# A change to a kernel

A Trainium2 kernel in raw Bass. Each change is traced through the code before it is run; then its result is given, and at the end why.

## The inputs

From the reference program:

~~~python
kernel_name = 'mk_perceiver_d2_seqx_r2_989c77'
~~~

The reference program's inputs, by name, type and shape:

~~~text
x: float32 [1, 512, 512]
ctx_1024: float32 [1, 8192, 512]
L0_xattn_W_Q: float32 [512, 512]
L0_xattn_b_Q: float32 [512]
L0_xattn_W_K: float32 [512, 512]
L0_xattn_b_K: float32 [512]
L0_xattn_W_V: float32 [512, 512]
L0_xattn_b_V: float32 [512]
L0_xattn_W_O: float32 [512, 512]
L0_xattn_b_O: float32 [512]
L0_attn_W_in: float32 [512, 512]
L0_attn_Kx: float32 [256, 1, 3]
L0_attn_Kz: float32 [256, 1, 3]
L0_attn_W_xproj: float32 [48, 256]
L0_attn_W_dt: float32 [256, 32]
L0_attn_b_dt: float32 [256]
L0_attn_A_log: float32 [256, 8]
L0_attn_D: float32 [256]
L0_attn_W_out: float32 [512, 512]
L0_ffn_wg: float32 [512, 8]
L0_ffn_W1: float32 [8, 512, 2048]
L0_ffn_b1: float32 [8, 2048]
L0_ffn_W2: float32 [8, 2048, 512]
L0_ffn_b2: float32 [8, 512]
L1_xattn_in_proj_weight: float32 [1536, 512]
L1_xattn_in_proj_bias: float32 [1536]
L1_xattn_out_w: float32 [512, 512]
L1_xattn_out_b: float32 [512]
L1_attn_Wq: float32 [512, 512]
L1_attn_Wk: float32 [512, 512]
L1_attn_Wv: float32 [512, 512]
L1_attn_Wb: float32 [512, 4]
L1_attn_conv_q: float32 [4, 512]
L1_attn_conv_k: float32 [4, 512]
L1_attn_conv_v: float32 [4, 512]
L1_attn_g_rms: float32 [128]
L1_attn_Wo: float32 [512, 512]
L1_attn_ln_g: float32 [512]
L1_attn_ln_b: float32 [512]
L1_ffn_router_w: float32 [8, 512]
L1_ffn_router_b: float32 [8]
L1_ffn_gate_w: float32 [8, 2048, 512]
L1_ffn_up_w: float32 [8, 2048, 512]
L1_ffn_down_w: float32 [8, 512, 2048]
~~~

## The kernel

This version passes the check below. Parts that the changes do not touch are left out, as marked.

~~~python
from contextlib import ExitStack
import concourse.bass as bass
from concourse import mybir
F32 = mybir.dt.float32
F32R = mybir.dt.float32r
I32 = mybir.dt.int32
U32 = mybir.dt.uint32
ALU = mybir.AluOpType
ACT = mybir.ActivationFunctionType
X = mybir.AxisListType.X
P = 128
TOK, D = 512, 512
TT, KD = TOK // P, D // P
# ... lines 14 to 17 left out
HEADS, DH = 16, 32
EPS = 1e-5
INNER, DSTATE, DTRANK = 256, 8, 32
DHEADS = 4
# ... lines 22 to 32 left out
    def up(self):
        self.total += self.unit
        return self.sem, self.unit
    def at(self, n):
        assert n > 0
        return self.sem, self.base + n * self.unit
# ... lines 39 to 41 left out
class Core:
# ... lines 43 to 46 left out
        self.psum = ctx.enter_context(nc.psum_tensor("psum", [P, 8, 512], F32))
        self.bank = [self.psum[:, b, :] for b in range(8)]
# ... lines 49 to 56 left out
    def signals(self, stage, names):
        return [self.semaphore(stage, n) for n in names.split()]
# ... lines 59 to 63 left out
        for engine in (self.pe, self.act, self.dve, self.pool, self.sp):
# ... lines 65 to 72 left out
class ProjectContext:
# ... lines 74 to 79 left out
    BESIDE = {"statistics": 9, "root": 10, "rows": 12, "turn": 16, "columns": 17, "query": (24, 28, 32, 36),
# ... lines 81 to 84 left out
        self.c, self.A, self.S, self.x, self.const, self.attention = c, A, S, x, const, attention
    def run(self):
        c, a = self.c, self.attention
        with ExitStack() as st:
# ... lines 89 to 94 left out
            self.nothing = c.sb(st, "nothing", [P, D], side="right")
            self.vrow = c.sb(st, "vrow", [P, HEADS, CHUNK // P, DH], side="right")
            self.w_high, self.w_low, self.ctx_high, self.ctx_low = c.signals(st, "w_high w_low ctx_high ctx_low")
            self.k_made, self.v_made, self.k_high, self.k_low, self.v_copied = c.signals(st, "k_made v_made k_high k_low v_copied")
            self.w_in = c.landings(st, "w_in_0 w_in_1 w_in_2 w_in_3")
            self.ctx_in, self.bias_in, self.x_in = c.landings(st, "ctx_in bias_in x_in")
            self.zeroed, = c.signals(st, "zeroed")
# ... lines 102 to 122 left out
        A, S, a = self.A, self.S, self.attention
# ... lines 124 to 182 left out
        w, cparts, bank, a = self.w, self.cparts, self.c.bank, self.attention
# ... lines 184 to 216 left out
    def on_act(self, act):
# ... lines 218 to 233 left out
        def beside(i):
            if i == self.BESIDE["root"]:
                a.norm.root_on_act(act)
            if i == self.BESIDE["columns"]:
# ... lines 238 to 246 left out
        for m in range(self.CHUNKS):
# ... lines 248 to 250 left out
            for b in range(KD):
# ... lines 252 to 255 left out
                act.activation(self.kparts[:, b, 0, :], self.c.bank[self.K_BANK + b % 2], ACT.Identity, bias=self.bk[:, l, b:b + 1]).then_inc(*self.k_high.up())
# ... lines 257 to 269 left out
    def on_dve(self, dve):
# ... lines 271 to 275 left out
        def beside(i):
# ... lines 277 to 279 left out
            if i == self.BESIDE["rows"]:
# ... lines 281 to 313 left out
class LateValues:
    ROOM, TILES, PRODUCTS = 4, CHUNK // P, 3 * KD
    def __init__(self, c, S, st, late, banks):
        self.c, self.S, self.late, self.banks = c, S, late, [c.bank[b] for b in banks]
# ... lines 318 to 321 left out
        self.made, self.copied = c.signals(st, "late_made late_copied")
    def hold_weights(self, st, side="left"):
        self.rows = self.c.sb(st, f"late_rows{self.late[0]}", [P, 2, HEADS, self.TILES, DH], side=side)
        self.w = self.c.sb(st, f"late_w{self.late[0]}", [P, 2, KD, D], F32R, side=side)
    def hold_context(self, st, side="left"):
# ... lines 327 to 334 left out
    def store(self, sp, i):
        sp.wait_ge(*self.copied.at((i + 1) * self.TILES))
        sp.dma_start(values_of_chunk(self.S, 1, ProjectContext.LATE[self.late[0] + i]), self.rows[:, i % 2].rearrange("p h t d -> p h (t d)")).then_inc(*self.out[i % 2].up())
# ... lines 338 to 351 left out
    def on_act(self, act, u):
# ... lines 353 to 356 left out
        act.copy(self.rows[:, i % 2, :, t, :], self.banks[u % 2].rearrange("p (h d) -> p h d", h=HEADS)).then_inc(*self.copied.up())
class Normalize:
    def __init__(self, c, st, x, name, banks=range(KD), left=True):
        self.c, self.x, self.left = c, x, left
        self.taken = 0 if left else TT
        self.rows = c.sb(st, name + "_rows", [P, TT, D])
        self.cols = c.sb(st, name + "_cols", [P, KD, TOK])
# ... lines 364 to 367 left out
        self.stat, self.root, self.row, self.turned, self.col = c.signals(st, f"{name}_stat {name}_root {name}_row {name}_turned {name}_col")
# ... lines 369 to 371 left out
    def statistics_on_dve(self, dve):
# ... lines 373 to 380 left out
        dve.tensor_scalar(self.std[:, :, 0], self.mv[:, :, 1], EPS, None, ALU.add).then_inc(*self.stat.up())
    def rows_on_dve(self, dve):
        dve.wait_ge(*self.root.at(1))
        dve.reciprocal(self.std[:, :, 0], self.std[:, :, 1]).then_inc(*self.stat.up())
        dve.wait_ge(*self.stat.at(self.taken + TT + 2))
        for t in range(TT):
            dve.tensor_scalar(self.rows[:, t, :], self.x[:, t, :], self.mv[:, t, 0:1], self.std[:, t, 0:1], ALU.subtract, ALU.mult).then_inc(*self.row.up())
# ... lines 388 to 390 left out
    def root_on_act(self, act):
        act.wait_ge(*self.stat.at(self.taken + TT + 1))
        act.activation(self.std[:, :, 1], self.std[:, :, 0], ACT.Sqrt).then_inc(*self.root.up())
    def columns_on_act(self, act):
        for t in range(TT):
            act.wait_ge(*self.turned.at(t + 1))
            act.copy(self.cols[:, :, t * P:(t + 1) * P], self.banks[t].rearrange("p (k n) -> p k n", k=KD)).then_inc(*self.col.up())
    def on_pe(self, pe):
        for t in range(TT):
            pe.wait_ge(*self.row.at(t + 1))
            for k in range(KD):
                last = pe.transpose(self.banks[t][:, k * P:(k + 1) * P], self.rows[:, t, k * P:(k + 1) * P], self.c.ident[:])
# ... lines 403 to 409 left out
class CrossAttention:
# ... lines 411 to 426 left out
    def __init__(self, c, A, S, x, l, late=None):
        self.c, self.A, self.S, self.x, self.l, self.late = c, A, S, x, l, late
# ... lines 429 to 445 left out
    def hold(self, st):
# ... lines 447 to 463 left out
        self.q_made, self.q_f, self.q_high, self.q_low = c.signals(st, "q_made q_f q_high q_low")
        self.first, self.first_read, self.columns, self.negated, self.ones_row = c.signals(st, "first_scores first_read maxima_columns maxima_negated ones_row")
# ... lines 466 to 469 left out
        self.norm = Normalize(c, st, self.x, f"ln_a{l}", banks, left=l == 1)
# ... lines 471 to 497 left out
    def run(self):
        c, l = self.c, self.l
        with ExitStack() as st:
# ... lines 501 to 510 left out
            self.rows = c.sb(st, f"head_rows{l}", [P, TT, D])
            self.at = c.sb(st, f"heads{l}", [P, KD, TOK])
            self.wo_in, = c.landings(st, "wo_in")
            self.second, self.second_half, self.exp, self.half = c.signals(st, "second_scores second_half exp_done exp_half")
            self.sum_pool, self.sum_dve, self.weighed, self.taken = c.signals(st, "sum_by_pool sum_by_dve block_weighed partial_taken")
            self.folded, self.inverse, self.finished, self.biased = c.signals(st, "head_folded total_inverse head_finished head_biased")
            self.at_turned, self.at_copied, self.out_made, self.out_added = c.signals(st, "at_turned at_copied out_made out_added")
# ... lines 518 to 525 left out
        for at, which in ((0, 0), (1, 1), (2, 0)):
# ... lines 527 to 531 left out
        for at, which in ((0, 0), (1, 0), (2, 1)):
# ... lines 533 to 565 left out
    def query_on_pe(self, pe, b):
# ... lines 567 to 569 left out
        linear_t(pe, self.q_banks[b], self.wq, self.norm.cols, b).then_inc(*self.q_made.up())
# ... lines 571 to 587 left out
    def ones_on_act(self, act, s, part):
        act.copy(self.ks[s][part][3 * DH:self.KROWS, :], self.c.ones[3 * DH:self.KROWS, 0:1].to_broadcast([1, self.PART])).then_inc(*self.ones_row.up())
# ... lines 590 to 624 left out
        part, at = divmod(keys, self.PART)
# ... lines 626 to 632 left out
    def first_on_dve(self, dve, k):
# ... lines 634 to 636 left out
        if i == self.UNITS - 1:
            dve.wait_ge(*self.first_read.at(k + 1))
            dve.tensor_reduce(self.col_max[:], self.maxima[:, h % 2], X, ALU.max).then_inc(*self.columns.up())
            if h > 1:
                dve.wait_ge(*self.row_in[h % 2].at(TT * (h // 2)))
            dve.wait_ge(*self.columns.at(h + 1))
            dve.tensor_scalar(self.neg_max[:, h % 2, :], self.col_max[:], -1.0, None, ALU.mult).then_inc(*self.negated.up())
    def on_pe(self, pe):
        c, ks, qs, vs, pt, bank = self.c, self.ks, self.qs, self.vs, self.pt, self.c.bank
# ... lines 646 to 709 left out
        def turn_heads(k):
            pe.wait_ge(*self.biased.at((k + 1) * HEADS // KD))
            b = k if k < self.EARLY_OUT else self.SECOND_BANK + 1
            for t in range(TT):
                last = pe.transpose(bank[b][:, t * P:(t + 1) * P], self.rows[:, t, k * P:(k + 1) * P], c.ident[:])
# ... lines 715 to 789 left out
    def on_dve(self, dve):
        bank = self.c.bank
        def finish_head(h):
            folded = bank[self.OUT_BANK][:, 0:TT * (DH + 1)].rearrange("p (t d) -> p t d", t=TT)
            dve.wait_ge(*self.folded.at(h + 1))
            dve.reciprocal(self.total[:, :, None], folded[:, :, DH:DH + 1]).then_inc(*self.inverse.up())
            dve.wait_ge(*self.inverse.at(h + 1))
            rows = self.rows[:, :, h * DH:(h + 1) * DH]
            dve.tensor_tensor(rows, folded[:, :, 0:DH], self.total[:, :, None].to_broadcast([P, TT, DH]), ALU.mult).then_inc(*self.finished.up())
# ... lines 799 to 801 left out
            dve.tensor_tensor(rows, rows, self.bv[:, None, h * DH:(h + 1) * DH].to_broadcast([P, TT, DH]), ALU.add).then_inc(*self.biased.up())
# ... lines 803 to 833 left out
class SelectiveScan:
# ... lines 835 to 838 left out
        self.c, self.A, self.S, self.x = c, A, S, x
    def run(self):
        c, CB = self.c, self.CB
        with ExitStack() as st:
# ... lines 843 to 848 left out
            self.summed = c.sb(st, "conv_sum", [P, KD, TOK])
# ... lines 850 to 865 left out
            self.edge, self.h_made, self.h_copied, self.tap, self.silued = c.signals(st, "edge h_made h_copied conv_tap silued")
            self.proj_made, self.dt_copied, self.bc_done, self.dt_made = c.signals(st, "proj_made dt_copied bc_done dt_made")
            self.soft_in, self.soft_abs, self.soft_act, self.soft_out, self.clipped = c.signals(st, "soft_in soft_abs soft_act soft_out clipped")
            self.decayed, = c.signals(st, "decayed")
            self.bc_out, self.term_in = c.landings(st, "bc_out_0 bc_out_1"), c.landings(st, "term_in_0 term_in_1")
            self.step, self.scanned, self.weighed, self.added = c.signals(st, "scan_step scanned state_weighed state_added")
            self.y_made, self.out_made, self.x_added = c.signals(st, "y_made scan_out_made scan_x_added")
# ... lines 873 to 903 left out
    def on_pe(self, pe):
        c, CB, bank = self.c, self.CB, self.c.bank
# ... lines 906 to 908 left out
        for b in range(KD):
            linear_t(pe, bank[b], self.w_in, self.norm.cols, b).then_inc(*self.h_made.up())
        pe.wait_ge(*self.chan_in.at(2))
        pe.wait_ge(*self.silued.at(CB))
# ... lines 913 to 929 left out
        pe.wait_ge(*self.silued.at(KD))
# ... lines 931 to 942 left out
    def on_act(self, act):
        c, CB, bank = self.c, self.CB, self.c.bank
        self.norm.on_act(act)
        def silu(b):
            act.wait_ge(*self.tap.at((b + 1) * self.TAPS))
            act.activation(self.conv[:, b, :], self.summed[:, b, :], ACT.Silu).then_inc(*self.silued.up())
# ... lines 949 to 957 left out
        for which in range(2):
            act.activation(self.bc[:, which, :], bank[5 + which][0:DSTATE, :], ACT.Tanh, scale=(-1.0, 1.0)[which]).then_inc(*self.bc_done.up())
        act.wait_ge(*self.soft_abs.at(1))
        act.activation(self.soft_tmp[:], self.soft_tmp[:], ACT.Exp, scale=-1.0).then_inc(*self.soft_act.up())
        act.wait_ge(*self.soft_act.at(1))
        act.activation(self.soft_tmp[:], self.soft_tmp[:], ACT.Ln, bias=1.0).then_inc(*self.soft_act.up())
        def decays(i):
            if i >= self.RING:
                act.wait_ge(*self.scanned.at(i - self.RING + 1))
            act.activation(self.decay[:, i % self.RING, :], self.delta[i % CB], ACT.Exp, scale=self.rate[:, i % CB, i // CB:i // CB + 1]).then_inc(*self.decayed.up())
# ... lines 968 to 972 left out
    def on_dve(self, dve):
        c, CB, bank, chan = self.c, self.CB, self.c.bank, self.chan
# ... lines 975 to 980 left out
        for b in range(KD):
            dve.wait_ge(*self.h_copied.at(b + 1))
            dve.tensor_scalar(self.summed[:, b, :], self.padded[:, b, 0:TOK], chan[:, b, 0:1], None, ALU.mult).then_inc(*self.tap.up())
            for j in range(1, self.TAPS):
                dve.wait_ge(*self.tap.at(self.TAPS * b + j))
                dve.scalar_tensor_tensor(self.summed[:, b, :], self.padded[:, b, j:j + TOK], chan[:, b, j:j + 1], self.summed[:, b, :], ALU.mult, ALU.add).then_inc(*self.tap.up())
# ... lines 987 to 1005 left out
        dve.wait_ge(*self.silued.at(KD))
# ... lines 1007 to 1029 left out
class Router:
    def __init__(self, c, st, l, norm, wr, br):
        n = f"route{l}_"
        self.c, self.norm, self.wr, self.br = c, norm, wr, br
# ... lines 1034 to 1040 left out
        self.scored, self.logit, self.top, self.indexed, self.hot_made = c.signals(st, f"{n}scored {n}logit {n}top {n}indexed {n}hot")
        self.chosen_made, self.counted, self.rank_made = c.signals(st, f"{n}chosen {n}counted {n}rank")
    def scores_on_pe(self, pe):
        pe.wait_ge(*self.norm.col.at(KD))
        for t in range(TT):
            for k in range(KD):
                last = pe.matmul(self.c.bank[4][:, t * EXPERTS:(t + 1) * EXPERTS], self.norm.cols[:, k, t * P:(t + 1) * P], self.wr[:, k, :], start=k == 0, stop=k == KD - 1)
# ... lines 1048 to 1057 left out
    def best_on_dve(self, dve):
# ... lines 1059 to 1069 left out
        dve.tensor_tensor(self.hot[:], self.c.iota[:, None, None, 0:EXPERTS].to_broadcast([P, TT, 2, EXPERTS]),
                          self.indexf[:, :, 0:2, None].to_broadcast([P, TT, 2, EXPERTS]), ALU.is_equal).then_inc(*self.hot_made.up())
# ... lines 1072 to 1077 left out
class Experts:
# ... lines 1079 to 1081 left out
    def __init__(self, c, A, S, x, l, out=None):
        self.c, self.A, self.S, self.x, self.l, self.out = c, A, S, x, l, out
# ... lines 1084 to 1087 left out
    def run(self):
        c, l = self.c, self.l
        with ExitStack() as st:
# ... lines 1091 to 1127 left out
            self.zeroed, self.plan, self.exped, self.slot_made, self.rows_known = c.signals(st, "zeroed plan exped slot_made rows_known")
            self.high, self.low = c.signals(st, "piece_high piece_low")
            self.x_turned, self.xg_high, self.xg_low = c.signals(st, "x_turned xg_high xg_low")
            self.used, self.silu, self.h_done, self.h_turned, self.gelu, self.ht_high, self.ht_low = c.signals(st, "piece_used silu_done h_done h_turned gelu_done ht_high ht_low")
            self.y_done, self.x_added = c.signals(st, "y_done x_added")
            self.first_ranked, self.selected = c.signals(st, "first_ranked selected")
            self.placed, self.spread_made, self.spread_turned, self.spread_copied, self.last_made = c.signals(st, "placed spread_made spread_turned spread_copied last_made")
# ... lines 1135 to 1189 left out
    def plan_top1_on_dve(self, dve):
# ... lines 1191 to 1205 left out
        dve.reciprocal(weight, total).then_inc(*plan.up())
# ... lines 1207 to 1210 left out
        dve.tensor_tensor(prod[:], hot, self.c.iota[:, None, 0:EXPERTS].to_broadcast([P, TT, EXPERTS]), ALU.mult).then_inc(*plan.up())
# ... lines 1212 to 1225 left out
    def plan_top2_on_dve(self, dve):
# ... lines 1227 to 1240 left out
        dve.reciprocal(w1, w2).then_inc(*plan.up())
# ... lines 1242 to 1259 left out
        dve.tensor_tensor(prod[:], prod[:], more[:, None, :].to_broadcast([P, TT, EXPERTS]), ALU.mult).then_inc(*plan.up())
        dve.tensor_tensor(self.chosen[:], router.rank[:], own[:, None, :].to_broadcast([P, TT, EXPERTS]), ALU.add).then_inc(*plan.up())
# ... lines 1262 to 1274 left out
        dve.tensor_tensor(self.owner[:], end[0:1, None, :].to_broadcast([1, MORE1, EXPERTS]),
                          c.iota[0:1, 0:MORE1, None].to_broadcast([1, MORE1, EXPERTS]), ALU.is_le).then_inc(*plan.up())
# ... lines 1277 to 1317 left out
    def on_pool(self, pool):
        pool.wait_ge(*self.norm.row.at(TT))
        for n in range(self.choices):
            pool.wait_ge(*self.rows_known.at(n + 1))
            for t in range(TT):
                pool.indirect_dma_start(self.S["x_slots"], bass.IndirectOffsetOnAxis(ap=self.row_of[:, n, t:t + 1], axis=0), self.norm.rows[:, t, :], None).then_inc(*self.x_sent.up())
# ... lines 1324 to 1329 left out
    def back(self, t, n):
        return (self.norm.rows[:, t, :], self.norm.cols[:, t, :])[n]
    def on_pe(self, pe):
        c, bank, ht, cut, JB = self.c, self.c.bank, self.ht, self.cut, self.JB
        def select_x():
            pe.wait_ge(*self.selected.at(TT))
            for k in range(KD):
                for t in range(TT):
                    last = pe.matmul(bank[self.X_BANK][:, k * P:(k + 1) * P], self.norm.rows[:, t, k * P:(k + 1) * P], self.select[:, t, :], start=t == 0, stop=t == TT - 1)
# ... lines 1339 to 1410 left out
        bank, JB, last_piece = self.c.bank, self.JB, self.tiles * self.pieces
# ... lines 1412 to 1461 left out
        bank, JB, last_piece = self.c.bank, self.JB, self.tiles * self.pieces
# ... lines 1463 to 1483 left out
            dve.tensor_tensor(to, source, high.bitcast(F32), ALU.subtract).then_inc(*self.ht_low.up())
        def add_back():
            for t in range(TT):
                dve.wait_ge(*self.y_back[t].at(self.choices))
                for n in range(self.choices):
                    if n:
                        dve.wait_ge(*self.x_added.at(t * self.choices + n))
                    dve.scalar_tensor_tensor(self.x[:, t, :], self.back(t, n), self.gate[n][:, t:t + 1], self.x[:, t, :], ALU.mult, ALU.add).then_inc(*self.x_added.up())
        for g in range(self.EARLY_LOWS, self.AHEAD):
            low(g)
        x_low(0)
        for j in range(self.tiles):
            g, per = j * self.pieces + self.AHEAD, self.pieces // FB - 1
            if j + 1 == self.SPREAD_TILE:
                self.spread_last_on_dve(dve)
            for fb in range(FB):
                for i in range(per):
                    low(g + per * fb + i)
                leave_hidden(j, fb)
                if fb:
                    leave_turned(j, fb - 1)
            for db in range(FB):
                low(g + self.pieces - FB + db)
                if db == 0:
                    leave_turned(j, FB - 1)
                if db == 1 and j + 1 < self.tiles:
                    x_low(j + 1)
            if not self.two:
                if j > 1:
                    dve.wait_ge(*self.y_out[j % 2].at(j // 2))
                if j + 1 == self.tiles:
                    add_back()
                dve.wait_ge(*self.used.at((j + 1) * self.pieces))
                dve.wait_ge(*self.bias2_in[j % 2].at(j // 2 + 1))
                dve.tensor_tensor(self.yrow[:, j % 2, :], bank[self.OUT_BANK], self.bias2[:, j % 2, :], ALU.add).then_inc(*self.y_done.up())
        if self.two:
            add_back()
        for t in range(TT):
            dve.wait_ge(*self.last_made.at(t + 1))
            dve.wait_ge(*self.x_added.at((t + 1) * self.choices))
            dve.tensor_tensor(self.x[:, t, :], self.x[:, t, :], bank[t], ALU.add).then_inc(*self.x_added.up())
            if not self.two:
                dve.wait_ge(*self.x_added.at(TT * self.choices + t + 1))
                leave_statistics(self.c, dve, self.x, t)
def over_heads(mask):
    return mask[:, None, :].to_broadcast([P, DHEADS, P])
def heads_of(bank):
    return bank.rearrange("p (h n) -> p h n", h=DHEADS)
def flat(a):
# ... lines 1533 to 1538 stand in the diff
        c = self.c
        with ExitStack() as st:
            self.w = [c.sb(st, "dw_" + n, [P, KD, D]) for n in "qkvo"]
            self.wb = c.sb(st, "dw_b", [P, KD, DHEADS])
            self.taps = c.sb(st, "taps", [P, 3, KD, CONV])
            self.g_rms = c.sb(st, "g_rms", [P, 1])
            self.ln = c.sb(st, "ln_gb", [P, 2, D])
            self.padded = c.sb(st, "dpadded", [P, 2, TOK + CONV - 1])
            self.feat = [c.sb(st, "feat_" + n, [P, DHEADS, TOK]) for n in "qkv"]
            self.conv = c.sb(st, "dconv", [P, 2, TOK])
            self.square = c.sb(st, "dsquare", [P, 2, TOK])
            self.beta = c.sb(st, "beta", [P, TT, DHEADS])
            self.lengths = c.sb(st, "lengths", [P, 2 * DHEADS * TT])
            self.diag = c.sb(st, "diag", [P, 2, TT, P])
            self.below, self.below_t, self.inv, self.inv_t, self.qk, self.vrow, self.krow = (
                c.sb(st, n, [P, TT, DHEADS, P]) for n in ("d_below", "d_below_t", "d_inv", "d_inv_t", "d_qk", "d_vrow", "d_krow"))
            self.prod = c.sb(st, "d_prod", [P, 2, DHEADS, P])
            self.state = c.sb(st, "d_state", [P, 2, DHEADS, P])
            self.rhs = c.sb(st, "d_rhs", [P, DHEADS, P])
            self.u = c.sb(st, "d_u", [P, 2, DHEADS, P])
            self.o = c.sb(st, "d_o", [P, TT, DHEADS, P])
            self.rms = c.sb(st, "d_rms_of", [P, 2, TT, DHEADS])
            self.stats = c.sb(st, "y_stats", [P, TT, 6])
            self.mv = c.sb(st, "y_mv", [P, TT, 2])
            self.std = c.sb(st, "y_std", [P, TT, 2])
            self.norm = Normalize(c, st, self.x, "ln_d")
            self.w_in = c.landings(st, "dq_in dk_in dv_in do_in")
            self.small_in, = c.landings(st, "small_in")
            self.zeroed, self.x_biased, self.made, self.copied, self.tap, self.silued = c.signals(st, "zeroed x_biased feat_made feat_copied d_tap d_silued")
            self.squared, self.summed, self.beta_made, self.beta_done = c.signals(st, "squared summed beta_made beta_done")
            self.length, self.rooted, self.diag_made, self.spread, self.unit = c.signals(st, "length rooted diag_made length_spread unit")
            self.gram_made, self.below_done, self.qk_made, self.qk_done = c.signals(st, "gram_made below_done qk_made qk_done")
            self.v_turned, self.v_done, self.k_turned, self.k_done, self.b_turned, self.b_done = c.signals(st, "v_turned v_done k_turned k_done b_turned b_done")
# ... lines 1572 to 1578 stand in the diff
            self.features_on_act(c.act)
            self.features_on_pe(c.pe)
            self.features_on_pool(c.pool)
            self.inverse_on_dve(c.dve)
            self.inverse_on_act(c.act)
            self.inverse_on_pe(c.pe)
            self.inverse_on_pool(c.pool)
            self.chunks_on_dve(c.dve)
            self.chunks_on_act(c.act)
            self.chunks_on_pe(c.pe)
            self.chunks_on_pool(c.pool)
            self.output_on_pe(c.pe)
            self.output_on_act(c.act)
            self.output_on_dve(c.dve)
            c.barrier()
    def loads(self, sp):
        for to, n, landed in zip(self.w, "qkvo", self.w_in):
            sp.dma_start(to[:], self.A["d_w" + n]).then_inc(*landed.up())
        sp.dma_start(self.taps[:], self.A["d_taps"]).then_inc(*self.small_in.up())
        sp.dma_start(self.wb[:], self.A["d_wb"]).then_inc(*self.small_in.up())
        sp.dma_start(self.g_rms[:], self.A["d_rms"]).then_inc(*self.small_in.up())
        sp.dma_start(self.ln[:, 0, :], self.A["d_lng"].partition_broadcast(P)).then_inc(*self.small_in.up())
        sp.dma_start(self.ln[:, 1, :], self.A["d_lnb"].partition_broadcast(P)).then_inc(*self.small_in.up())
    def four(self, pe, bank, lhs, rhs):
        for h in range(DHEADS):
            last = pe.matmul(bank[:, h * P:(h + 1) * P], lhs(h), rhs(h), start=True, stop=True)
        return last
    def four_transposes(self, pe, bank, of):
        for h in range(DHEADS):
            last = pe.transpose(bank[:, h * P:(h + 1) * P], of(h), self.c.ident[:])
        return last
    def features_on_pe(self, pe):
        bank, cols = self.c.bank, self.norm.cols
        def sum_squares(n):
            pe.wait_ge(*self.squared.at(n + 1))
            for t in range(TT):
                last = pe.matmul(bank[4][:, n * TT + t:n * TT + t + 1], self.square[:, n % 2, t * P:(t + 1) * P], self.c.ones[:, 0:1], start=True, stop=True)
            last.then_inc(*self.summed.up())
        self.norm.on_pe(pe)
        pe.wait_ge(*self.norm.col.at(KD))
        for n in range(3 * DHEADS):
            if n % DHEADS == 0:
                pe.wait_ge(*self.w_in[n // DHEADS].at(1))
            if n > 1:
                pe.wait_ge(*self.copied.at(n - 1))
            linear_t(pe, bank[n % 2], self.w[n // DHEADS], cols, n % DHEADS).then_inc(*self.made.up())
            if 2 < n < 2 * DHEADS + 3:
                sum_squares(n - 3)
        pe.wait_ge(*self.small_in.at(5))
        for t in range(TT):
            for k in range(KD):
                last = pe.matmul(bank[5][:, t * DHEADS:(t + 1) * DHEADS], cols[:, k, t * P:(t + 1) * P], self.wb[:, k, :], start=k == 0, stop=k == KD - 1)
        last.then_inc(*self.beta_made.up())
        for m in range(2 * DHEADS):
            pe.wait_ge(*self.diag_made.at(m + 1))
            if m > 1:
                pe.wait_ge(*self.unit.at(m - 1))
            pe.matmul(bank[6 + m % 2], self.c.ones[:], self.diag[:, m % 2].rearrange("p t n -> p (t n)"), start=True, stop=True).then_inc(*self.spread.up())
    def features_on_act(self, act):
        bank = self.c.bank
        def silu(n):
            act.wait_ge(*self.tap.at(CONV * (n + 1)))
            act.activation(self.feat[n // DHEADS][:, n % DHEADS, :], self.conv[:, n % 2, :], ACT.Silu).then_inc(*self.silued.up())
        act.wait_ge(*self.zeroed.at(1))
        self.norm.on_act(act)
        for n in range(3 * DHEADS):
            act.wait_ge(*self.made.at(n + 1))
            if n > 1:
                act.wait_ge(*self.tap.at(CONV * (n - 1)))
# ... lines 1648 to 1658 stand in the diff
        self.norm.on_dve(dve)
        dve.wait_ge(*self.small_in.at(5))
        for n in range(3 * DHEADS):
            i, b, r = n // DHEADS, n % DHEADS, n % 2
            dve.wait_ge(*self.copied.at(n + 1))
            if n > 1:
                dve.wait_ge(*self.silued.at(n - 1))
            dve.tensor_scalar(self.conv[:, r, :], self.padded[:, r, 0:TOK], taps[:, i, b, 0:1], None, ALU.mult).then_inc(*self.tap.up())
# ... lines 1667 to 1674 stand in the diff
            of = self.feat[n // DHEADS][:, n % DHEADS, :]
            dve.wait_ge(*self.spread.at(m + 1))
            dve.tensor_tensor(of, of, bank[6 + m % 2], ALU.mult).then_inc(*self.unit.up())
    def features_on_pool(self, pool):
        pool.wait_ge(*self.norm.row.at(TT))
        pool.wait_ge(*self.small_in.at(5))
        for t in range(TT):
            pool.tensor_tensor(self.x[:, t, :], self.x[:, t, :], self.ln[:, 1, :], ALU.add).then_inc(*self.x_biased.up())
        for n in range(2 * DHEADS):
            of = self.feat[n // DHEADS][:, n % DHEADS, :]
            pool.wait_ge(*self.silued.at(n + 1))
            if n > 1:
                pool.wait_ge(*self.summed.at(n - 1))
            pool.tensor_tensor(self.square[:, n % 2, :], of, of, ALU.mult).then_inc(*self.squared.up())
        pool.wait_ge(*self.length.at(2))
        for m, n in enumerate([*range(DHEADS, 2 * DHEADS), *range(DHEADS)]):
            if m > 1:
                pool.wait_ge(*self.spread.at(m - 1))
            pool.tensor_tensor(self.diag[:, m % 2], self.c.ident[:, None, :].to_broadcast([P, TT, P]),
                               self.lengths[:, n * TT:(n + 1) * TT, None].to_broadcast([P, TT, P]), ALU.mult).then_inc(*self.diag_made.up())
    def inverse_on_pe(self, pe):
        c, bank = self.c, self.c.bank
        q, k, v = self.feat
        def gram(t):
            at = slice(t * P, (t + 1) * P)
# ... lines 1700 to 1706 stand in the diff
        for t in range(TT):
            at = slice(t * P, (t + 1) * P)
            if t:
                pe.wait_ge(*self.qk_done.at(t))
# ... lines 1711 to 1716 stand in the diff
            pe.wait_ge(*self.below_done.at(DHEADS * (t + 1)))
            if t > 1:
                pe.wait_ge(*self.b_done.at(t - 1))
            self.four_transposes(pe, bank[5 + t % 2], lambda h: self.below[:, t, h, :]).then_inc(*self.b_turned.up())
            if t + 2 < TT:
                gram(t + 2)
        def first_product(i):
            t = i % TT
            pe.wait_ge(*self.masked.at(i + 1))
            if i < TT:
                pe.wait_ge(*self.inv_begun.at(2 * (t + 1)))
                pe.wait_ge(*self.inv_t_begun.at(2 * (t + 1)))
            else:
                pe.wait_ge(*self.inv_done.at(i - TT + 1))
                pe.wait_ge(*self.inv_t_done.at(i - TT + 1))
            if i > 1:
                pe.wait_ge(*self.first_copied.at(i - 1))
            self.four(pe, bank[i % 2], lambda h: self.diag[:, i % 2, h, :], lambda h: self.inv[:, t, h, :]).then_inc(*self.first.up())
        def second_products(i):
            t, r, b = i % TT, i % 2, 2 + 2 * (i % 3)
            pe.wait_ge(*self.first_copied.at(i + 1))
            if i < 3:
                pe.wait_ge(*self.k_done.at(TT))
                pe.wait_ge(*self.b_done.at(TT))
                pe.wait_ge(*self.qk_done.at(TT))
            else:
                pe.wait_ge(*self.inv_t_done.at(i - 2))
            last = self.four(pe, bank[b + 1], lambda h: self.prod[:, r, h, :], lambda h: self.inv_t[:, t, h, :])
            if i < self.STEPS - TT:
                last = self.four(pe, bank[b], lambda h: self.inv_t[:, t, h, :], lambda h: self.prod[:, r, h, :])
            last.then_inc(*self.second.up())
        first_product(0)
        for i in range(1, self.STEPS):
            first_product(i)
            second_products(i - 1)
        second_products(self.STEPS - 1)
    def inverse_on_act(self, act):
        bank = self.c.bank
        for t in range(TT):
            act.wait_ge(*self.v_turned.at(t + 1))
            act.copy(flat(self.vrow[:, t]), bank[3]).then_inc(*self.v_done.up())
            act.wait_ge(*self.k_turned.at(t + 1))
            act.copy(flat(self.krow[:, t]), bank[4]).then_inc(*self.k_done.up())
            act.wait_ge(*self.b_turned.at(t + 1))
            act.copy(flat(self.below_t[:, t]), bank[5 + t % 2]).then_inc(*self.b_done.up())
        for i in range(self.STEPS):
            act.wait_ge(*self.first.at(i + 1))
            act.copy(flat(self.prod[:, i % 2]), bank[i % 2]).then_inc(*self.first_copied.up())
    def inverse_on_dve(self, dve):
        c, bank = self.c, self.c.bank
# ... lines 1767 to 1773 left out
        for t in range(TT):
            dve.wait_ge(*self.qk_made.at(t + 1))
            dve.tensor_tensor(self.qk[:, t], heads_of(bank[2]), over_heads(c.upto), ALU.mult).then_inc(*self.qk_done.up())
# ... lines 1777 to 1786 left out
        def subtract_products(i):
            t, b = i % TT, 2 + 2 * (i % 3)
            dve.wait_ge(*self.second.at(i + 1))
            if i < TT:
                dve.wait_ge(*self.inv_begun.at(2 * (t + 1)))
                dve.wait_ge(*self.inv_t_begun.at(2 * (t + 1)))
            else:
                dve.wait_ge(*self.inv_t_done.at(i - TT + 1))
            if i < self.STEPS - TT:
                dve.tensor_tensor(self.inv[:, t], self.inv[:, t], heads_of(bank[b]), ALU.subtract).then_inc(*self.inv_done.up())
            dve.tensor_tensor(self.inv_t[:, t], self.inv_t[:, t], heads_of(bank[b + 1]), ALU.subtract).then_inc(*self.inv_t_done.up())
        mask_level(0)
        mask_level(1)
        for i in range(1, self.STEPS):
            if i + 1 < self.STEPS:
                mask_level(i + 1)
            subtract_products(i - 1)
        subtract_products(self.STEPS - 1)
    def inverse_on_pool(self, pool):
        for t in range(TT):
            pool.wait_ge(*self.below_done.at(DHEADS * (t + 1)))
            pool.tensor_tensor(self.inv[:, t], self.below[:, t], over_heads(self.c.level0), ALU.mult).then_inc(*self.inv_begun.up())
            pool.wait_ge(*self.inv_begun.at(2 * t + 1))
            pool.tensor_tensor(self.inv[:, t], over_heads(self.c.ident), self.inv[:, t], ALU.subtract).then_inc(*self.inv_begun.up())
    def chunks_on_pe(self, pe):
        bank = self.c.bank
        q, k, v = self.feat
        def chunk_output(t):
            at, b = slice(t * P, (t + 1) * P), bank[4 + t % 2]
            if t > 1:
                pe.wait_ge(*self.o_done.at(t - 1))
            for h in range(DHEADS):
                pe.matmul(b[:, h * P:(h + 1) * P], q[:, h, at], self.state[:, t % 2, h, :], start=True, stop=False)
                last = pe.matmul(b[:, h * P:(h + 1) * P], self.qk[:, t, h, :], self.u[:, t % 2, h, :], start=False, stop=True)
            last.then_inc(*self.o_made.up())
        for t in range(TT):
            at, s = slice(t * P, (t + 1) * P), t % 2
            pe.wait_ge(*self.state_done.at(t + 1))
            self.four(pe, bank[0], lambda h: k[:, h, at], lambda h: self.state[:, s, h, :]).then_inc(*self.ks_made.up())
            if t:
                chunk_output(t - 1)
            pe.wait_ge(*self.rhs_done.at(2 * (t + 1)))
            pe.wait_ge(*self.inv_t_done.at(self.STEPS - TT + t + 1))
            self.four(pe, bank[1], lambda h: self.inv_t[:, t, h, :], lambda h: self.rhs[:, h, :]).then_inc(*self.u_made.up())
            pe.wait_ge(*self.u_done.at(t + 1))
            if t + 1 < TT:
                self.four(pe, bank[2], lambda h: self.krow[:, t, h, :], lambda h: self.u[:, s, h, :]).then_inc(*self.kv_made.up())
        chunk_output(TT - 1)
    def chunks_on_act(self, act):
        bank = self.c.bank
# ... lines 1837 to 1853 stand in the diff
            dve.wait_ge(*self.ks_made.at(t + 1))
            dve.wait_ge(*self.v_done.at(t + 1))
            dve.tensor_tensor(self.rhs[:], self.vrow[:, t], heads_of(bank[0]), ALU.subtract).then_inc(*self.rhs_done.up())
            dve.wait_ge(*self.rhs_done.at(2 * t + 1))
            dve.tensor_tensor(self.rhs[:], self.rhs[:], self.beta[:, t, :, None].to_broadcast([P, DHEADS, P]), ALU.mult).then_inc(*self.rhs_done.up())
            if t + 1 < TT:
                dve.wait_ge(*self.kv_made.at(t + 1))
                dve.wait_ge(*self.state_done.at(t + 1))
# ... lines 1862 to 1868 stand in the diff
            pool.tensor_tensor(self.qk[:, t], self.o[:, t], self.o[:, t], ALU.mult).then_inc(*self.o_squared.up())
    def output_on_pe(self, pe):
        bank, cols = self.c.bank, self.norm.cols
# ... lines 1872 to 1902 stand in the diff
            dve.tensor_tensor(y[:, t, :], y[:, t, :], self.c.bank[t], ALU.add).then_inc(*self.y_step.up())
            dve.wait_ge(*self.y_step.at(5 * t + 1))
            dve.bn_stats(self.stats[:, t, :], y[:, t, :]).then_inc(*self.y_step.up())
            dve.wait_ge(*self.y_step.at(5 * t + 2))
            dve.bn_aggr(self.mv[:, t, :], self.stats[:, t, :]).then_inc(*self.y_step.up())
            dve.wait_ge(*self.y_step.at(5 * t + 3))
            dve.tensor_scalar(self.std[:, t, 0:1], self.mv[:, t, 1:2], EPS, None, ALU.add).then_inc(*self.y_step.up())
            dve.scalar_tensor_tensor(y[:, t, :], y[:, t, :], self.mv[:, t, 0:1], ln[:, 0, :], ALU.subtract, ALU.mult).then_inc(*self.y_norm.up())
            dve.wait_ge(*self.y_root.at(t + 1))
            dve.reciprocal(self.std[:, t, 0:1], self.std[:, t, 1:2]).then_inc(*self.y_step.up())
            dve.wait_ge(*self.y_step.at(5 * t + 5))
            dve.wait_ge(*self.y_norm.at(2 * t + 1))
            dve.scalar_tensor_tensor(x[:, t, :], y[:, t, :], self.std[:, t, 0:1], x[:, t, :], ALU.mult, ALU.add).then_inc(*self.y_norm.up())
            dve.wait_ge(*self.y_norm.at(2 * t + 2))
            leave_statistics(self.c, dve, x, t)
def perceiver(nc, A, out):
    with ExitStack() as ctx:
        c = Core(nc, ctx)
        scratch = {
            "k": nc.dram_tensor("k_parts", [2, 2, D, KEYS], F32, kind="Internal").ap(),
            "v": nc.dram_tensor("v_heads", [2, HEADS, P, KT, DH], F32, kind="Internal").ap(),
            "x_slots": nc.dram_tensor("x_slots", [TILES1 * P, D], F32, kind="Internal").ap(),
            "y_slots": nc.dram_tensor("y_slots", [TILES1 * P, D], F32, kind="Internal").ap(),
            "late_context": nc.dram_tensor("late_context", [len(ProjectContext.LATE) * (CHUNK // P), P, 2 * KD * P], F32, kind="Internal").ap(),
            "late_weights": nc.dram_tensor("late_weights", [2, P, KD * D], F32, kind="Internal").ap(),
            "bc": nc.dram_tensor("bc_rows", [2, DSTATE, TOK], F32, kind="Internal").ap(),
            "q": nc.dram_tensor("q_parts", [2, 2, D, TOK], F32, kind="Internal").ap(),
        }
        x = c.sb(ctx, "x_rows", [P, TT, D])
        c.row_stats = c.sb(ctx, "row_stats", [P, TT, 6])
        const = c.sb(ctx, "constants", [P, CONST_COLS])
        c.ident, c.ones, c.iota, c.upto, c.lower, c.level0, c.fold, c.spare = (
            const[:, CONST_AT[n][0]:CONST_AT[n][1]] for n in ("ident", "ones", "iota", "upto", "lower", "level0", "fold", "spare"))
        c.level_t = [const[:, CONST_AT["level_t"][0] + k * P:CONST_AT["level_t"][0] + (k + 1) * P] for k in range(LEVELS)]
        with ExitStack() as st:
            attention = CrossAttention(c, A, scratch, x, 0)
            attention.hold(st)
            ProjectContext(c, A, scratch, x, const, attention).run()
            attention.run()
        SelectiveScan(c, A, scratch, x).run()
        Experts(c, A, scratch, x, 0).run()
        with ExitStack() as st:
            late = LateValues(c, scratch, st, (4, 6), (4, 5))
            attention = CrossAttention(c, A, scratch, x, 1, late)
            attention.hold(st)
            attention.hold_keys()
            with ExitStack() as place:
                late.hold_weights(place, "right")
                late.hold_context(place, "right")
# ... lines 1952 to 1970 left out
def arrange(np, x, ctx_1024, **w):
    def rows(a, k=None):
# ... lines 1973 to 1982 left out
    A = {
# ... lines 1984 to 1986 left out
        "wq": np.stack([rows(w["L0_xattn_W_Q"]), rows(ipw[0:D].T)]),
        "wk": np.stack([rows(w["L0_xattn_W_K"]), rows(ipw[D:2 * D].T)]),
        "wv": np.stack([rows(w["L0_xattn_W_V"]), rows(ipw[2 * D:].T)]),
        "wo": np.stack([rows(w["L0_xattn_W_O"]), rows(w["L1_xattn_out_w"].T)]),
# ... lines 1991 to 1994 left out
        "w_in": rows(w["L0_attn_W_in"].T),
        "w_out": rows(w["L0_attn_W_out"].T),
        "w_xproj": rows(w["L0_attn_W_xproj"].T),
        "w_dt": w["L0_attn_W_dt"].T,
        "chan": np.concatenate([
            rows(np.concatenate([w["L0_attn_Kx"], w["L0_attn_Kz"]]).reshape(D, 3)),
            rows(np.concatenate([w["L0_attn_b_dt"]] * 2).reshape(D, 1)),
            rows(np.concatenate([w["L0_attn_D"]] * 2).reshape(D, 1)),
            rows(np.concatenate([w["L0_attn_A_log"]] * 2))], 2),
        "moe0_router": rows(w["L0_ffn_wg"]),
# ... lines 2005 to 2007 left out
        "d_wq": rows(w["L1_attn_Wq"]), "d_wk": rows(w["L1_attn_Wk"]), "d_wv": rows(w["L1_attn_Wv"]),
        "d_wo": rows(w["L1_attn_Wo"]), "d_wb": rows(w["L1_attn_Wb"]),
        "d_taps": np.stack([rows(w["L1_attn_conv_" + n].T) for n in "qkv"], 1),
        "d_rms": w["L1_attn_g_rms"].reshape(P, 1),
        "d_lng": w["L1_attn_ln_g"], "d_lnb": w["L1_attn_ln_b"],
        "moe1_router": rows(w["L1_ffn_router_w"].T),
# ... lines 2014 to 2028 left out
~~~

## The check

Each version is built for the chip and then run in the instruction-level simulator with its race detector on. The run must end, and the outputs must be finite and agree with the reference within bounds. A version can fail by a data race, a semaphore race, a deadlock, NaN or inf, wrong values, a read of memory that it has not written, or a refusal by the build. The simulator fills memory that was never written with NaN and refuses most reads of bytes that still belong to an earlier tile.

## Change 1, to the kernel above

~~~diff
--- before.py
+++ after.py
@@ -1533,6 +1533,7 @@
     return a.rearrange("p h n -> p (h n)")
 class DeltaRule:
     STEPS = (LEVELS - 1) * TT
+    TURN_BANKS = (4, 6, 7, 5)
     def __init__(self, c, A, x):
         self.c, self.A, self.x = c, A, x
     def run(self):
@@ -1572,7 +1573,7 @@
             self.inv_begun, self.inv_t_begun, self.masked, self.first = c.signals(st, "inv_begun inv_t_begun masked first_product")
             self.first_copied, self.second, self.inv_done, self.inv_t_done = c.signals(st, "first_copied second_product inv_done inv_t_done")
             self.ks_made, self.rhs_done, self.u_made, self.u_done, self.kv_made, self.state_done = c.signals(st, "ks_made rhs_done u_made u_done kv_made state_done")
-            self.o_made, self.o_done, self.o_squared, self.rms_step, self.rms_root = c.signals(st, "o_made o_done o_squared rms_step rms_root")
+            self.o_made, self.o_done, self.o_squared, self.rms_step, self.rms_root, self.rms_inverse = c.signals(st, "o_made o_done o_squared rms_step rms_root rms_inverse")
             self.scaled, self.o_turned, self.columns, self.y_made, self.y_step, self.y_root, self.y_norm = c.signals(st, "scaled o_turned o_columns y_made y_step y_root y_norm")
             self.loads(c.sp)
             self.features_on_dve(c.dve)
@@ -1648,11 +1649,11 @@
             act.copy(self.padded[:, n % 2, CONV - 1:], bank[n % 2]).then_inc(*self.copied.up())
             if n:
                 silu(n - 1)
+        act.wait_ge(*self.length.at(1))
+        act.activation(self.lengths[:], self.lengths[:], ACT.Sqrt).then_inc(*self.rooted.up())
         silu(3 * DHEADS - 1)
         act.wait_ge(*self.beta_made.at(1))
         act.activation(self.beta[:], bank[5][:, 0:TT * DHEADS].rearrange("p (t h) -> p t h", t=TT), ACT.Sigmoid).then_inc(*self.beta_done.up())
-        act.wait_ge(*self.length.at(1))
-        act.activation(self.lengths[:], self.lengths[:], ACT.Sqrt).then_inc(*self.rooted.up())
     def features_on_dve(self, dve):
         bank, taps = self.c.bank, self.taps
         dve.memset(self.padded[:, :, 0:CONV - 1], 0.0).then_inc(*self.zeroed.up())
@@ -1667,8 +1668,9 @@
             for j in range(1, CONV):
                 dve.wait_ge(*self.tap.at(CONV * n + j))
                 dve.scalar_tensor_tensor(self.conv[:, r, :], self.padded[:, r, j:j + TOK], taps[:, i, b, j:j + 1], self.conv[:, r, :], ALU.mult, ALU.add).then_inc(*self.tap.up())
-        dve.wait_ge(*self.summed.at(2 * DHEADS))
-        dve.tensor_scalar(self.lengths[:], bank[4][:, 0:2 * DHEADS * TT], 1e-6, None, ALU.add).then_inc(*self.length.up())
+            if n + 2 == 3 * DHEADS:
+                dve.wait_ge(*self.summed.at(2 * DHEADS))
+                dve.tensor_scalar(self.lengths[:], bank[4][:, 0:2 * DHEADS * TT], 1e-6, None, ALU.add).then_inc(*self.length.up())
         dve.wait_ge(*self.rooted.at(1))
         dve.reciprocal(self.lengths[:], self.lengths[:]).then_inc(*self.length.up())
         for m, n in enumerate([*range(DHEADS, 2 * DHEADS), *range(DHEADS)]):
@@ -1700,7 +1702,6 @@
             if t > 1:
                 pe.wait_ge(*self.below_done.at(DHEADS * (t - 1)))
             self.four(pe, bank[t % 2], lambda h: k[:, h, at], lambda h: k[:, h, at]).then_inc(*self.gram_made.up())
-        pe.wait_ge(*self.silued.at(3 * DHEADS))
         pe.wait_ge(*self.unit.at(DHEADS))
         gram(0)
         gram(1)
@@ -1711,6 +1712,7 @@
                 pe.wait_ge(*self.k_done.at(t))
             else:
                 pe.wait_ge(*self.unit.at(2 * DHEADS))
+                pe.wait_ge(*self.silued.at(3 * DHEADS))
             self.four(pe, bank[2], lambda h: k[:, h, at], lambda h: q[:, h, at]).then_inc(*self.qk_made.up())
             self.four_transposes(pe, bank[3], lambda h: v[:, h, at]).then_inc(*self.v_turned.up())
             self.four_transposes(pe, bank[4], lambda h: k[:, h, at]).then_inc(*self.k_turned.up())
@@ -1837,17 +1839,31 @@
         def chunk_output(t):
             act.wait_ge(*self.o_made.at(t + 1))
             act.copy(flat(self.o[:, t]), bank[4 + t % 2]).then_inc(*self.o_done.up())
+        def root(t):
+            act.wait_ge(*self.rms_step.at(2 * t + 2))
+            act.activation(self.rms[:, 1, t], self.rms[:, 0, t], ACT.Sqrt).then_inc(*self.rms_root.up())
         for t in range(TT):
             if t:
                 chunk_output(t - 1)
             act.wait_ge(*self.u_made.at(t + 1))
             act.copy(flat(self.u[:, t % 2]), bank[1]).then_inc(*self.u_done.up())
+            if t > 1:
+                root(t - 2)
         chunk_output(TT - 1)
+        root(TT - 2)
+        root(TT - 1)
     def chunks_on_dve(self, dve):
         bank = self.c.bank
         def mean_square(t):
             dve.wait_ge(*self.o_squared.at(t + 1))
             dve.tensor_reduce(self.rms[:, 0, t], self.qk[:, t], X, ALU.add).then_inc(*self.rms_step.up())
+            dve.wait_ge(*self.rms_step.at(2 * t + 1))
+            dve.tensor_scalar(self.rms[:, 0, t], self.rms[:, 0, t], 1.0 / P, EPS, ALU.mult, ALU.add).then_inc(*self.rms_step.up())
+        def scale(t):
+            dve.wait_ge(*self.rms_root.at(t + 1))
+            dve.reciprocal(self.rms[:, 0, t], self.rms[:, 1, t]).then_inc(*self.rms_inverse.up())
+            dve.wait_ge(*self.rms_inverse.at(t + 1))
+            dve.tensor_tensor(self.o[:, t], self.o[:, t], self.rms[:, 0, t, :, None].to_broadcast([P, DHEADS, P]), ALU.mult).then_inc(*self.scaled.up())
         dve.memset(flat(self.state[:, 0]), 0.0).then_inc(*self.state_done.up())
         for t in range(TT):
             s = t % 2
@@ -1862,7 +1878,12 @@
                 dve.tensor_tensor(self.state[:, 1 - s], self.state[:, s], heads_of(bank[2]), ALU.add).then_inc(*self.state_done.up())
             if t:
                 mean_square(t - 1)
+            if t > 2:
+                scale(t - 3)
+        scale(TT - 3)
+        scale(TT - 2)
         mean_square(TT - 1)
+        scale(TT - 1)
     def chunks_on_pool(self, pool):
         for t in range(TT):
             pool.wait_ge(*self.o_done.at(t + 1))
@@ -1872,31 +1893,24 @@
         pe.wait_ge(*self.w_in[3].at(1))
         for t in range(TT):
             pe.wait_ge(*self.scaled.at(t + 1))
-            self.four_transposes(pe, bank[4 + t], lambda h: self.o[:, t, h, :]).then_inc(*self.o_turned.up())
+            if t == 0:
+                pe.wait_ge(*self.o_done.at(TT - 1))
+            self.four_transposes(pe, bank[self.TURN_BANKS[t]], lambda h: self.o[:, t, h, :]).then_inc(*self.o_turned.up())
         for t in range(TT):
             pe.wait_ge(*self.columns.at(t + 1))
             for h in range(DHEADS):
                 last = pe.matmul(bank[t], cols[:, h, t * P:(t + 1) * P], self.w[3][:, h, :], start=h == 0, stop=h == DHEADS - 1)
             last.then_inc(*self.y_made.up())
     def output_on_act(self, act):
-        act.wait_ge(*self.rms_step.at(TT + 1))
-        act.activation(self.rms[:, 1], self.rms[:, 0], ACT.Sqrt).then_inc(*self.rms_root.up())
         act.wait_ge(*self.small_in.at(5))
         for t in range(TT):
             act.wait_ge(*self.o_turned.at(t + 1))
-            act.activation(self.norm.cols[:, :, t * P:(t + 1) * P], heads_of(self.c.bank[4 + t]), ACT.Identity, scale=self.g_rms[:, 0:1]).then_inc(*self.columns.up())
+            act.activation(self.norm.cols[:, :, t * P:(t + 1) * P], heads_of(self.c.bank[self.TURN_BANKS[t]]), ACT.Identity, scale=self.g_rms[:, 0:1]).then_inc(*self.columns.up())
         for t in range(TT):
             act.wait_ge(*self.y_step.at(5 * t + 4))
             act.activation(self.std[:, t, 1:2], self.std[:, t, 0:1], ACT.Sqrt).then_inc(*self.y_root.up())
     def output_on_dve(self, dve):
-        rms, y, x, ln = self.rms, self.norm.rows, self.x, self.ln
-        dve.wait_ge(*self.rms_step.at(TT))
-        dve.tensor_scalar(rms[:, 0], rms[:, 0], 1.0 / P, EPS, ALU.mult, ALU.add).then_inc(*self.rms_step.up())
-        dve.wait_ge(*self.rms_root.at(1))
-        dve.reciprocal(rms[:, 0], rms[:, 1]).then_inc(*self.rms_step.up())
-        dve.wait_ge(*self.rms_step.at(TT + 2))
-        for t in range(TT):
-            dve.tensor_tensor(self.o[:, t], self.o[:, t], rms[:, 0, t, :, None].to_broadcast([P, DHEADS, P]), ALU.mult).then_inc(*self.scaled.up())
+        y, x, ln = self.norm.rows, self.x, self.ln
         dve.wait_ge(*self.x_biased.at(TT))
         for t in range(TT):
             dve.wait_ge(*self.y_made.at(t + 1))
~~~

### Trace

1. The hunks in order.
   - `TURN_BANKS = (4, 6, 7, 5)` is a new class constant.
   - A signal `rms_inverse` is added, giving six names and six targets.
   - ACT: the in-place `Sqrt` of `lengths` moves ahead of `silu(11)` and the beta `Sigmoid`.
   - DVE: the `lengths` read of bank 4 moves into the tap loop at n = 10.
   - PE: the wait on `silued` 12 moves from before `gram(0)` to the t = 0 branch before the qk products.
   - chunks_on_act gains `root(t)`, and chunks_on_dve gains an epsilon step in `mean_square` and a new `scale(t)`.
   - output_on_pe turns into banks 4, 6, 7, 5 with a wait on `o_done` 3, and output_on_act reads the same banks.
   - The batched root, reciprocal and scaling are removed from output_on_act and output_on_dve.

2. Can the early `lengths` step at n = 10 stall? DVE there waits `summed.at(8)`. PE issues `sum_squares(n - 3)` for n = 3..10, so the eighth is `sum_squares(7)`, after the linear of n = 10. That linear needs `copied` 9. The sum needs `squared` 8, which Pool makes after `silued` 8 and `summed` 6. ACT issues `silu(7)` in its n = 8 trip, and `summed` 6 comes from PE's n = 8. None of these needs DVE past its n = 10 taps. For n = 11, PE needs `copied` 10, ACT needs `tap` 4*10, and DVE needs `copied` 12 and `silued` 10. ACT then does `silu(10)` after tap 44, waits `length` 1, and roots. DVE waits `rooted` 1 only after its n = 11 taps, and `silu(11)` comes after the root. No cycle.

3. Is bank 4 complete and quiet at the early read? Columns run to 7*4 + 3 = 31, and 2*4*4 = 32 columns are read after `summed` 8. PE's next writes go to banks 1 and 5, then the spreads to 6 and 7. Its next bank 4 write is the k transposes, behind `unit` 8, which DVE raises after this read. Each sum is a start-and-stop matmul, so clearing the bank's bits harms no sum. `lengths` passes DVE, `length` 1, ACT, `rooted` 1, DVE, `length` 2, Pool. Every handoff has a wait.

4. What did `silued` 12 before `gram(0)` protect? `gram` reads only k, `feat[1]`, that is n = 4..7. The unit order is `range(DHEADS, 2*DHEADS)` first, so `unit` 4 covers exactly those. Grams 0 and 1 write banks 0 and 1, whose last ACT reads are copies 10 and 11. DVE waited `copied` 12 before the units, so `unit` 4 carries that. The first read of v is the transpose into bank 3 at t = 0, after the moved wait. The qk product reads q, covered by `unit` 8. Units write q and k while `silu(11)` writes v, so those are disjoint.

5. Bank 5 needs its own look. Formerly `rooted` came after the `Sigmoid` read of bank 5, so every unit implied that beta had been read. Now the root precedes it. PE writes bank 5 at t = 0 with `four_transposes(pe, bank[5 + t % 2], ...)` after `below_done.at(4)`. `silued` 12 does not cover the `Sigmoid`, which is issued after `silu(11)`. The order therefore hangs on whether `below_done` follows `beta_done`. The lines that make `below` (1767 to 1773 and 1777 to 1786) are left out. The printed code signals `beta_done` but shows no wait for it anywhere, and `below_done` rises once per head. This remains the open dependency, and no printed line establishes a fault. DVE's later beta read in the chunks is safe anyway: `v_done`, raised by ACT after the `Sigmoid`, is waited before it.

6. Does `mean_square` count correctly? It runs for 0, 1, 2, 3 in order and raises `rms_step` to 2t+1 and then 2t+2. The in-place scalar step waits 2t+1, so the same-engine read after write is closed, as the Trainium skill's VectorE page demands. `root(t)` waits 2t+2, which is 2, 4, 6, 8. Roots are issued as 0 at t = 2, 1 at t = 3, then 2 and 3, so `rms_root.at(t + 1)` matches. `scale` runs 0, 1, 2, 3, and `rms_inverse` and `scaled` are t+1 each. The reciprocal overwrites `rms[:, 0, t]` only after ACT's read. Its result is waited before the product. The shapes are [P, 4] and [P, 4, 128], all in SBUF and all fp32.

7. Could the interleaving deadlock?
   - ACT t = 2: `chunk_output(1)`, u copy 3, then `root(0)` needing `rms_step` 2. DVE makes it at t = 1 after `kv_made` 2 and `o_squared` 1. These need u copy 2 and `o_done` 1, both in ACT's t = 1 trip.
   - ACT t = 3: `root(1)` needs step 4, made at DVE t = 2 after `kv_made` 3 and `o_done` 2, both from ACT before `root(0)` or from PE beyond it.
   - DVE t = 3: rhs 8 is raised first, then `mean_square(2)` needs `o_done` 3 from the start of ACT t = 3, then `scale(0)`.
   - Tail: `scale(1)` needs `root(1)`. `scale(2)` needs `root(2)`, which follows `chunk_output(3)`. That needs u 4, whose rhs 8 is already posted. `mean_square(3)` needs `o_done` 4, `root(3)` then needs step 8, and `scale(3)` ends it.
   Every wait points backwards.

8. Is `o[:, t]` free when scaled? Pool reads it for the square and raises `o_squared`, which DVE waited in `mean_square(t)` before `scale(t)`. Pool waited ACT's `o_done`. Pool overwrites `qk[:, t]` after `o_done` t+1, which follows PE's `o_made`, the last reader. PE transposes `o` after `scaled.at(t + 1)`.

9. Turn banks, one at a time. Bank 4: last written by `chunk_output(2)` and read by ACT under `o_done` 3. The new wait is exactly `o_done.at(3)`, and it is needed because `scaled` 1 proves only `o_done` 1 directly. Banks 6 and 7: last used by the second products with i % 3 == 2. PE waited `inv_t_done.at(STEPS)` at chunk t = 3, and `first_product` waited every `inv_done`. Bank 5: written by `chunk_output(3)` and read under `o_done` 4. `scaled` 4 implies `rms_root` 4, step 8, `o_squared` 4 and `o_done` 4. ACT reads bank `TURN_BANKS[t]` after `o_turned` t+1 while PE writes another bank, so there is no collision. Heads fill 4*128 = 512 columns, one full bank.

10. The y products use banks 0 to 3. Bank 0 is released by `rhs_done` 8, bank 1 by `u_done` 4, bank 2 by `state_done` 4, and bank 3 by the inverse waits. All were waited by PE. `norm.cols` is rewritten by ACT after `beta_made` 1, the last earlier PE use. The removed `rms_step` waits leave no stale count: no printed `rms_step` wait for `TT + 1` or `TT + 2` remains. `output_on_dve` no longer uses the name `rms` in any printed line.

11. Weighing: deadlock, counts, shapes and bank reuse all close. The riskiest new access is the output transpose into bank 4 while chunk results may still be drained, closed by `pe.wait_ge(*self.o_done.at(TT - 1))`. The one residual doubt is bank 5 against the delayed `Sigmoid`, whose order depends on unprinted lines. Were it unordered, the result would be a data race. The printed lines support a pass as the forecast.

Verdict before the run: it passes the check (chance of passing: 87 in 100).

### Result

The version passed the check. It also gave the right result on a Trainium2 chip.

## Why change 1 passed

A near version failed with a data race:

~~~text
PsumBankConflict: PSUM bank conflict (core 0): PE WRITE(psum) and the earlier Activation READ(psum) both use PSUM bank 5, partitions 0-31, and nothing orders them: the earlier instruction is Activation instruction #2208 and engine PE is only synchronized with Activation instructions through #2207.
Prior Instruction I-31321 : ACT TensorCopy wait:S[o_made_79]>=4 out=[dt.float32@d_o_set+1536:[[2048, 128], [1, 512]]] in=[dt.float32@psum_set+2560:[[4096, 128], [1, 512]]]  update:S[o_done_80]++1
[cut]
~~~

From that version to this one:

~~~diff
--- before.py
+++ after.py
@@ -1534,4 +1534,5 @@
 class DeltaRule:
     STEPS = (LEVELS - 1) * TT
+    TURN_BANKS = (4, 6, 7, 5)
     def __init__(self, c, A, x):
         self.c, self.A, self.x = c, A, x
@@ -1893,5 +1894,7 @@
         for t in range(TT):
             pe.wait_ge(*self.scaled.at(t + 1))
-            self.four_transposes(pe, bank[4 + t], lambda h: self.o[:, t, h, :]).then_inc(*self.o_turned.up())
+            if t == 0:
+                pe.wait_ge(*self.o_done.at(TT - 1))
+            self.four_transposes(pe, bank[self.TURN_BANKS[t]], lambda h: self.o[:, t, h, :]).then_inc(*self.o_turned.up())
         for t in range(TT):
             pe.wait_ge(*self.columns.at(t + 1))
@@ -1903,5 +1906,5 @@
         for t in range(TT):
             act.wait_ge(*self.o_turned.at(t + 1))
-            act.activation(self.norm.cols[:, :, t * P:(t + 1) * P], heads_of(self.c.bank[4 + t]), ACT.Identity, scale=self.g_rms[:, 0:1]).then_inc(*self.columns.up())
+            act.activation(self.norm.cols[:, :, t * P:(t + 1) * P], heads_of(self.c.bank[self.TURN_BANKS[t]]), ACT.Identity, scale=self.g_rms[:, 0:1]).then_inc(*self.columns.up())
         for t in range(TT):
             act.wait_ge(*self.y_step.at(5 * t + 4))
~~~

The easiest place to break is PSUM bank 5. `chunk_output(3)` drains `bank[4 + t % 2]`, which is bank 5, on ACT and raises `o_done` to 4. The near version turned heads into `bank[4 + t]`, so t = 1 wrote bank 5 after only `scaled` 2. That value proves `root(1)`, which ACT issues just before `chunk_output(3)`. This fits the message: PE is ordered through Activation #2207, while the bank 5 read, #2208, waits `o_made` 4 and updates `o_done`.

`TURN_BANKS = (4, 6, 7, 5)` moves bank 5 to t = 3. The wait `scaled.at(4)` follows `rms_root` 4, `rms_step` 8, `o_squared` 4 and so `o_done` 4. Banks 6 and 7, taken at t = 1 and 2, had their last second products consumed before PE passed its `inv_t_done` waits. ACT reads through the same table.

The added `o_done.at(TT - 1)` names bank 4's last drain. That order already existed: on DVE `mean_square(2)` waits `o_squared` 3 before `scale(0)`. The message names bank 5 only.

The deciding rule is in the message and in the Trainium skill's PSUM page: two engines on one bank and quadrant must be ordered.

The trace in hindsight. The forecast was right. Step 9 decided it: "`scaled` 4 implies `rms_root` 4, step 8, `o_squared` 4 and `o_done` 4" is the chain that the near version lacked at t = 1.

Step 9 is false in "it is needed because `scaled` 1 proves only `o_done` 1 directly": DVE passes `o_squared` 3 in `mean_square(2)` before `scale(0)`, so `scaled` 1 already follows `o_done` 3. Step 11 repeats this by calling bank 4 the riskiest access "closed by" that wait; the access that failed nearby was bank 5.

Step 5 rested on left-out lines. The race detector's pass settles that doubt for the checker; the printed code does not show the ordering line.

To carry over. When a batched stage is split per chunk and starts before the last chunk drains, check for each trip that the semaphore value waited on implies the last read of the very PSUM bank that trip writes. The last drained bank belongs to a trip whose wait covers that drain.
